# A change to a kernel

A Trainium2 kernel in Tile for eight cores. Each change is traced through the code before it is run; then its result is given, and at the end why.

## The inputs

From the reference program:

~~~python
kernel_name = 'mk_pixart_resid_d1_seqx_r8_b65e8d'
~~~

The reference program's inputs, by name, type and shape, before any split over the cores:

~~~text
x: bfloat16 [4, 512, 128]
ctx_1024: bfloat16 [4, 77, 128]
condB_tau: bfloat16 [4]
fside_BxS2_0: bfloat16 [4, 77]
L0_xcond_Wq: bfloat16 [128, 128]
L0_xcond_bq: bfloat16 [128]
L0_xcond_Wk: bfloat16 [128, 128]
L0_xcond_bk: bfloat16 [128]
L0_xcond_Wv: bfloat16 [128, 128]
L0_xcond_bv: bfloat16 [128]
L0_xcond_Wo: bfloat16 [128, 128]
L0_xcond_bo: bfloat16 [128]
L0_ffn_expert_sel: bfloat16 [64, 128]
L0_ffn_keys: bfloat16 [64, 128, 128]
L0_ffn_values: bfloat16 [64, 128, 128]
~~~

## The kernel

This version passes the check below. Lines that stand in the diff are not repeated here, as marked.

~~~python
import math
import concourse.tile as tile
from concourse import mybir, bass
from concourse.masks import make_identity
from concourse.libnrt import PhysicalAddress, get_dma_mask_from_physical, logical_to_physical_core_id
BF = mybir.dt.bfloat16
F32 = mybir.dt.float32
ACT = mybir.ActivationFunctionType
OP = mybir.AluOpType
AX = mybir.AxisListType
BATCH = ("core_a", "core_b")
KC = 8
NQ = 16
def input_shard_spec():
    return {
        "x": (BATCH, "hbm", None),
        "ctx_1024": (BATCH, None, None),
# ... lines 18 to 261 stand in the diff
                rank = arm.logical % 8
                base = arm.logical - rank
                pd = logical_to_physical_core_id(base, arm.node_id_4, trn_type="TRN2")
                pa = PhysicalAddress.from_phys(pd)
                msk = get_dma_mask_from_physical(arm.pa.phys, pd)
                cc.remote_dma(gath[:, rank], osb[:], remote_sem=recv, pid=pa.pnc, routing_id=pa.rid, dma_engine_mask=msk)
                if rank == 0:
                    tot = 0
                    for r in range(8):
                        pr = logical_to_physical_core_id(base + r, arm.node_id_4, trn_type="TRN2")
                        tot += get_dma_mask_from_physical(pr, pd).bit_count()
                    cc.wait_inc(recv, tot, acquire=[gath[:]])
        ov = out[:].flatten().rearrange("(r p j d) -> p r j d", r=8, p=128, j=2)
        nc.sync.dma_start(out=ov[:, 0:4], in_=gath[:, 0:4])
        nc.scalar.dma_start(out=ov[:, 4:8], in_=gath[:, 4:8])
~~~

## The check

Each version is built for the chip and then run in the instruction-level simulator with its race detector on. The run must end, and the outputs must be finite and agree with the reference within bounds. A version can fail by a data race, a semaphore race, a deadlock, NaN or inf, wrong values, a read of memory that it has not written, or a refusal by the build. The simulator fills memory that was never written with NaN and refuses most reads of bytes that still belong to an earlier tile. Tile gives a tile its slot at its first write; tiles of one tag take their slots in the order in which the code first writes them, while other ready work may be reordered; a deadlock over slots is found when the kernel is built.

## Change 1, to the kernel above

~~~diff
--- before.py
+++ after.py
@@ -18,244 +18,372 @@
         "condB_tau": (BATCH,),
         "fside_BxS2_0": (BATCH, None),
     }
+class Sched:
+    LAT = {"PE": 0.22, "ACT": 0.22, "DVE": 0.14, "POOL": 0.15, "SP": 2.1}
+    def __init__(self):
+        self.ops = []
+    def add(self, eng, dur, fn, deps=(), prio=0.0, lat=None, after=0.0, take=None, free=None):
+        op = dict(eng=eng if isinstance(eng, dict) else {eng: dur}, fn=fn, deps=[d for d in deps if d is not None],
+                  prio=prio, lat=lat, after=after, take=take, free=free, end=None, idx=len(self.ops))
+        self.ops.append(op)
+        return op
+    def run(self, slots):
+        free_at = {}
+        todo = list(self.ops)
+        slot_free = {k: [0.0] * n for k, n in slots.items()}
+        order = []
+        while todo:
+            best = None
+            for op in todo:
+                if any(d["end"] is None for d in op["deps"]):
+                    continue
+                ready = max([op["after"]] + [d["end"] for d in op["deps"]])
+                if op["take"]:
+                    if not slot_free[op["take"]]:
+                        continue
+                    ready = max(ready, min(slot_free[op["take"]]))
+                for e, dur in op["eng"].items():
+                    start = max(ready, free_at.get(e, 0.0))
+                    key = (start, op["prio"], dur, op["idx"])
+                    if best is None or key < best[0]:
+                        best = (key, op, e, dur, start)
+            assert best is not None, "schedule is stuck"
+            _, op, e, dur, start = best
+            free_at[e] = start + dur
+            op["end"] = start + dur + (self.LAT[e] if op["lat"] is None else op["lat"])
+            if op["take"]:
+                s = slot_free[op["take"]]
+                s.remove(min(s))
+            if op["free"]:
+                slot_free[op["free"]].append(op["end"])
+            op["on"] = e
+            op["start"] = start
+            order.append(op)
+            todo.remove(op)
+        order.sort(key=lambda o: o["start"])
+        for op in order:
+            op["fn"](op["on"])
+        return order
 def kernel(tc, ins, outs):
     nc = tc.nc
     out = outs[0]
     SC = 1.0 / math.sqrt(8.0)
+    S = Sched()
+    NSM, NH = 3, 4
     with tc.sbuf_pool(name="sb", bufs=1) as sb, tc.psum_pool(name="pacc", bufs=1) as pacc, \
-            tc.psum_pool(name="ph", bufs=4) as ph, tc.psum_pool(name="psm", bufs=2) as psm:
+            tc.psum_pool(name="ph", bufs=NH) as ph, tc.psum_pool(name="psm", bufs=NSM) as psm:
+        T = {}
         def hbank(name):
-            return ph.tile([128, 512], F32, name=name, tag="h")
+            T[name] = ph.tile([128, 512], F32, name=name, tag="h")
+            return T[name]
         def sbank(name, dt=F32):
-            return psm.tile([128, 512 if dt == F32 else 1024], dt, name=name, tag="s")
+            T[name] = psm.tile([128, 512 if dt == F32 else 1024], dt, name=name, tag="s")
+            return T[name]
+        def row(ap):
+            return ap.rearrange("(a b) -> a b", a=1)
         xs = sb.tile([128, 2, 128], BF, name="xs")
         ctx = sb.tile([77, 128], BF, name="ctx")
         wraw = {n: sb.tile([128, 128], BF, name="w" + n) for n in "qkvo"}
         sel = sb.tile([64, 128], BF, name="sel")
-        b64 = sb.tile([4, 64], BF, name="b64")
-        b128 = sb.tile([2, 128], BF, name="b128")
+        br = {n: sb.tile([1, 256 if n == "o" else 128], BF, name="b" + n) for n in "qkvo"}
         tau = sb.tile([1, 1], BF, name="tau")
         KA = sb.tile([73, 16, 77], BF, name="KA")
-        dl = sb.tile([65, 77], BF, name="dl")
-        nc.sync.dma_start(out=xs[:], in_=ins["x"][0].rearrange("(p j) d -> p j d", j=2))
-        nc.scalar.dma_start(out=ctx[:], in_=ins["ctx_1024"][0])
-        nc.sync.dma_start(out=wraw["k"][:], in_=ins["L0_xcond_Wk"][:])
-        nc.scalar.dma_start(out=wraw["q"][:], in_=ins["L0_xcond_Wq"][:])
-        nc.sync.dma_start(out=b64[0:2, :], in_=ins["L0_xcond_bq"][:].rearrange("(a b) -> a b", a=2))
-        nc.scalar.dma_start(out=b64[2:4, :], in_=ins["L0_xcond_bk"][:].rearrange("(a b) -> a b", a=2))
-        nc.sync.dma_start(out=dl[64:65, :], in_=ins["fside_BxS2_0"][:])
-        nc.scalar.dma_start(out=tau[:], in_=ins["condB_tau"][:].rearrange("(a b) -> a b", a=1))
-        nc.sync.dma_start(out=wraw["v"][:], in_=ins["L0_xcond_Wv"][:])
-        nc.sync.dma_start(out=wraw["o"][:], in_=ins["L0_xcond_Wo"][:])
-        nc.sync.dma_start(out=b128[0:1, :], in_=ins["L0_xcond_bo"][:].rearrange("(a b) -> a b", a=1))
-        nc.sync.dma_start(out=b128[1:2, :], in_=ins["L0_xcond_bv"][:].rearrange("(a b) -> a b", a=1))
-        nc.sync.dma_start(out=sel[:], in_=ins["L0_ffn_expert_sel"][:])
-        kch, vch = [], []
-        for c in range(64 // KC):
-            t = sb.tile([128, KC, 128], BF, name=f"kc{c}")
-            nc.sync.dma_start(out=t[:], in_=ins["L0_ffn_keys"][c * KC:(c + 1) * KC].rearrange("k d e -> d k e"))
-            kch.append(t)
-        for c in range(64 // KC):
-            t = sb.tile([128, KC, 128], BF, name=f"vc{c}")
-            nc.sync.dma_start(out=t[:], in_=ins["L0_ffn_values"][c * KC:(c + 1) * KC].rearrange("k d e -> d k e"))
-            vch.append(t)
-        nc.scalar.preload_act_table_set("natural_log_exp_and_others")
+        kch = [sb.tile([128, KC, 128], BF, name=f"kc{c}") for c in range(64 // KC)]
+        vch = [sb.tile([128, KC, 128], BF, name=f"vc{c}") for c in range(64 // KC)]
         ident = sb.tile([128, 128], BF, name="ident")
-        make_identity(nc, ident[:])
         eps = sb.tile([128, 1], F32, name="eps")
-        nc.gpsimd.memset(eps[:], 1e-5)
         ones = sb.tile([128, 128], BF, name="ones")
-        nc.gpsimd.memset(ones[:], 1.0)
+        mask8 = sb.tile([64, 8], BF, name="mask8")
+        hot8 = sb.tile([73, 16], BF, name="hot8")
         mask = sb.tile([64, 8, 77], BF, name="mask")
-        nc.gpsimd.memset(mask[:], 1.0)
-        nc.gpsimd.affine_select(out=mask[:], in_=mask[:], pattern=[[-8, 8], [0, 77]], compare_op=OP.is_ge,
-                                fill=0.0, base=0, channel_multiplier=1)
-        nc.gpsimd.affine_select(out=mask[:], in_=mask[:], pattern=[[8, 8], [0, 77]], compare_op=OP.is_ge,
-                                fill=0.0, base=7, channel_multiplier=-1)
-        nc.gpsimd.memset(KA[64:73, :, :], 0.0)
-        for g in range(2):
-            nc.gpsimd.affine_select(out=KA[64:73, g * 8:(g + 1) * 8, :], in_=KA[64:73, g * 8:(g + 1) * 8, :],
-                                    pattern=[[-1, 8], [0, 77]], compare_op=OP.not_equal, fill=1.0, base=-1,
-                                    channel_multiplier=1)
-        nc.gpsimd.tensor_copy(KA[64:65, :, :], dl[64:65, :].unsqueeze(1).to_broadcast([1, 16, 77]))
         VA = sb.tile([77, 16, 9], BF, name="VA")
-        nc.gpsimd.memset(VA[:, :, 8:9], 1.0)
         QA = [sb.tile([73, 2, 128], BF, name=f"QA{j}") for j in range(2)]
         NM = [sb.tile([128, 2, 73], BF, name=f"NM{j}") for j in range(2)]
-        for j in range(2):
-            nc.gpsimd.memset(QA[j][64:65, :, :], 1.0)
-            nc.gpsimd.memset(NM[j][:], 0.0)
-            nc.gpsimd.memset(NM[j][:, :, 64:65], 1.0)
         gath = sb.tile([128, 8, 2, 128], BF, name="gath")
-        nc.gpsimd.memset(gath[:], 0.0)
         mv = sb.tile([128, 2, 2], F32, name="mv")
         rstd = sb.tile([128, 2], F32, name="rstd")
         xc = [sb.tile([128, 128], BF, name=f"xc{j}") for j in range(2)]
         xn = [sb.tile([128, 128], BF, name=f"xn{j}") for j in range(2)]
         st = sb.tile([128, 2, 6], F32, name="st")
-        for j in range(2):
-            nc.vector.bn_stats(st[:, j, :], xs[:, j, :])
-            nc.vector.bn_aggr(mv[:, j, :], st[:, j, :])
-        nc.scalar.activation(rstd[:], mv[:, :, 1], ACT.Ln, bias=eps[:])
-        nc.scalar.activation(rstd[:], rstd[:], ACT.Exp, scale=-0.5)
-        for j in range(2):
-            nc.vector.tensor_scalar(xn[j][:], xs[:, j, :], mv[:, j, 0:1], rstd[:, j:j + 1], OP.subtract, OP.mult)
-            nc.vector.tensor_scalar(xc[j][:], xs[:, j, :], mv[:, j, 0:1], None, OP.subtract)
-        ctxT = sb.tile([128, 77], BF, name="ctxT")
-        wT = {n: sb.tile([128, 128], BF, name="wT" + n) for n in "qkvo"}
+        cw = sb.tile([128, 208], BF, name="cw")
+        wT = {n: sb.tile([128, 128], BF, name="wT" + n) for n in "qvo"}
         woC = sb.tile([128, 128], BF, name="woC")
         selT = sb.tile([128, 2, 64], BF, name="selT")
         xnT = [sb.tile([128, 128], BF, name=f"xnT{j}") for j in range(2)]
-        p = sbank("tA", BF)
-        nc.tensor.transpose(p[:, 0:77], ctx[:], ident[0:77, 0:77])
-        nc.tensor.transpose(p[:, 128:256], wraw["k"][:], ident[:])
-        nc.tensor.transpose(p[:, 256:384], wraw["q"][:], ident[:])
-        nc.vector.tensor_copy(ctxT[:], p[:, 0:77])
-        nc.scalar.copy(wT["k"][:], p[:, 128:256])
-        nc.scalar.copy(wT["q"][:], p[:, 256:384])
-        p = sbank("tB", BF)
-        for j in range(2):
-            nc.tensor.transpose(p[:, j * 128:(j + 1) * 128], xn[j][:], ident[:])
-            nc.scalar.copy(xnT[j][:], p[:, j * 128:(j + 1) * 128])
-        bc = sb.tile([2, 128], BF, name="bc")
-        bm = sb.tile([2, 1], F32, name="bm")
-        bqk = sb.tile([64, 4], F32, name="bqk")
-        bvo = sb.tile([128, 3], F32, name="bvo")
-        p = sbank("tC", BF)
-        nc.tensor.transpose(p[0:64, 0:4], b64[:], ident[0:4, 0:4])
-        nc.vector.tensor_copy(bqk[:], p[0:64, 0:4])
-        p = sbank("tau_p")
-        nc.tensor.matmul(p[:, 0:1], ones[0:1, :], tau[:], start=True, stop=True)
-        nc.vector.tensor_copy(bvo[:, 2:3], p[:, 0:1])
-        for g in range(2):
-            p = sbank(f"kp{g}")
-            nc.tensor.matmul(p[0:64, 0:77], wT["k"][:, g * 64:(g + 1) * 64], ctxT[:], start=True, stop=True)
-            nc.vector.scalar_tensor_tensor(KA[0:64, g * 8:(g + 1) * 8, :],
-                                           p[0:64, 0:77].unsqueeze(1).to_broadcast([64, 8, 77]),
-                                           bqk[:, 2 + g:3 + g], mask[:], OP.add, OP.mult)
-        for j in range(2):
-            p = sbank(f"qp{j}")
-            for g in range(2):
-                nc.tensor.matmul(p[0:64, g * 128:(g + 1) * 128], wT["q"][:, g * 64:(g + 1) * 64], xnT[j][:],
-                                 start=True, stop=True)
-                nc.vector.tensor_scalar(QA[j][0:64, g, :], p[0:64, g * 128:(g + 1) * 128], bqk[:, g:g + 1],
-                                        bvo[0:64, 2:3], OP.add, OP.mult)
-        p = sbank("tD", BF)
-        nc.tensor.transpose(p[:, 0:128], wraw["v"][:], ident[:])
-        nc.tensor.transpose(p[:, 128:256], wraw["o"][:], ident[:])
-        nc.tensor.transpose(p[:, 256:320], sel[:], ident[0:64, 0:64])
-        nc.scalar.copy(wT["v"][:], p[:, 0:128])
-        nc.scalar.copy(wT["o"][:], p[:, 128:256])
-        nc.scalar.copy(selT[:, 0, :], p[:, 256:320])
-        nc.scalar.mul(selT[:, 1, :], p[:, 256:320], -1.0)
+        cols = sb.tile([128, 2], F32, name="cols")
+        kb = sb.tile([64, 2, 77], BF, name="kb")
         wm = sb.tile([128, 1], F32, name="wm")
-        p = sbank("vp")
-        nc.tensor.matmul(p[0:77, 0:128], ctxT[:], wT["v"][:], start=True, stop=True)
-        nc.vector.tensor_copy(VA[:, :, 0:8], p[0:77, 0:128].rearrange("s (h e) -> s h e", e=8))
-        nc.vector.tensor_reduce(wm[:], wT["o"][:], AX.X, OP.add)
-        nc.vector.tensor_scalar(wm[:], wm[:], 1.0 / 128, None, OP.mult)
-        nc.vector.tensor_scalar(woC[:], wT["o"][:], wm[:], None, OP.subtract)
-        nc.vector.tensor_reduce(bm[:], b128[:], AX.X, OP.add)
-        nc.vector.tensor_scalar(bm[:], bm[:], 1.0 / 128, None, OP.mult)
-        nc.vector.tensor_scalar(bc[:], b128[:], bm[:], None, OP.subtract)
-        p = sbank("tE", BF)
-        nc.tensor.transpose(p[:, 0:2], bc[:], ident[0:2, 0:2])
-        nc.tensor.transpose(p[:, 2:4], b128[:], ident[0:2, 0:2])
-        nc.vector.tensor_copy(bvo[:, 0:1], p[:, 0:1])
-        nc.vector.tensor_copy(bvo[:, 1:2], p[:, 3:4])
-        acc = [pacc.tile([128, 512], F32, name=f"acc{j}") for j in range(2)]
+        bm = sb.tile([1, 1], F32, name="bm")
+        boC = sb.tile([1, 128], BF, name="boC")
+        acc = pacc.tile([128, 512], F32, name="acc")
         xcT = [sb.tile([128, 128], BF, name=f"xcT{j}") for j in range(2)]
         grow = [sb.tile([1, 64 * 128], BF, name=f"grow{j}") for j in range(2)]
         G = [[sb.tile([128, 16, 128], BF, name=f"G{j}_{c}") for c in range(4)] for j in range(2)]
+        R = [[sb.tile([128, 512], BF, name=f"R{j}_{q}") for q in range(NQ)] for j in range(2)]
+        osb = sb.tile([128, 2, 128], BF, name="osb")
+        ctxT = cw[:, 0:77]
+        def ld(dst, src, prio, dur=0.38, deps=(), lat=2.0, eng="SP"):
+            e = {"SP": nc.sync, "POOL": nc.gpsimd, "ACT": nc.scalar}[eng]
+            return S.add(eng, dur, lambda on: e.dma_start(out=dst, in_=src), deps=deps, prio=prio, lat=lat)
+        l_ctx = ld(ctx[:], ins["ctx_1024"][0], 0)
+        l_wk = ld(wraw["k"][:], ins["L0_xcond_Wk"][:], 1)
+        l_x = ld(xs[:], ins["x"][0].rearrange("(p j) d -> p j d", j=2), 2)
+        l_wq = ld(wraw["q"][:], ins["L0_xcond_Wq"][:], 3)
+        l_tau = ld(tau[:], row(ins["condB_tau"][:]), 4)
+        l_bk = ld(br["k"][:], row(ins["L0_xcond_bk"][:]), 5)
+        l_bq = ld(br["q"][:], row(ins["L0_xcond_bq"][:]), 6)
+        hot = []
+        l_wv = ld(wraw["v"][:], ins["L0_xcond_Wv"][:], 8)
+        l_wo = ld(wraw["o"][:], ins["L0_xcond_Wo"][:], 9)
+        l_k, l_v = [], []
+        l_k.append(ld(kch[0][:], ins["L0_ffn_keys"][0:KC].rearrange("k d e -> d k e"), 10, lat=3.5))
+        l_sel = ld(sel[:], ins["L0_ffn_expert_sel"][:], 11)
+        l_bv = ld(br["v"][:], row(ins["L0_xcond_bv"][:]), 12)
+        l_bo = S.add("SP", 0.38, lambda on: nc.sync.dma_start(
+            out=br["o"][:].rearrange("a (r d) -> a r d", r=2),
+            in_=row(ins["L0_xcond_bo"][:]).unsqueeze(1).to_broadcast([1, 2, 128])), prio=13)
+        for c in range(1, 64 // KC):
+            l_k.append(ld(kch[c][:], ins["L0_ffn_keys"][c * KC:(c + 1) * KC].rearrange("k d e -> d k e"), 14 + c, dur=1.46, lat=2.5))
+        for c in range(64 // KC):
+            l_v.append(ld(vch[c][:], ins["L0_ffn_values"][c * KC:(c + 1) * KC].rearrange("k d e -> d k e"), 30 + c, dur=1.46, lat=2.5))
+        nc.scalar.preload_act_table_set("natural_log_exp_and_others")
+        make_identity(nc, ident[:])
+        nc.gpsimd.memset(ones[:], 1.0)
+        nc.gpsimd.memset(hot8[64:73, :], 0.0)
+        for g in range(2):
+            nc.gpsimd.affine_select(out=hot8[64:73, g * 8:(g + 1) * 8], in_=hot8[64:73, g * 8:(g + 1) * 8], pattern=[[-1, 8]],
+                                    compare_op=OP.not_equal, fill=1.0, base=-1, channel_multiplier=1)
+        nc.gpsimd.memset(mask8[:], 1.0)
+        nc.gpsimd.affine_select(out=mask8[:], in_=mask8[:], pattern=[[-8, 8]], compare_op=OP.is_ge,
+                                fill=0.0, base=0, channel_multiplier=1)
+        nc.gpsimd.affine_select(out=mask8[:], in_=mask8[:], pattern=[[8, 8]], compare_op=OP.is_ge,
+                                fill=0.0, base=7, channel_multiplier=-1)
+        nc.gpsimd.memset(eps[:], 1e-5)
         for j in range(2):
+            nc.gpsimd.memset(QA[j][64:65, :, :], 1.0)
+            nc.gpsimd.memset(NM[j][:], 0.0)
+            nc.gpsimd.memset(NM[j][:, :, 64:65], 1.0)
+        nc.gpsimd.memset(VA[:, :, 8:9], 1.0)
+        nc.gpsimd.memset(gath[:], 0.0)
+        nc.vector.tensor_copy(KA[64:73, :, :], hot8[64:73, :].unsqueeze(2).to_broadcast([9, 16, 77]))
+        nc.scalar.copy(mask[:], mask8[:].unsqueeze(2).to_broadcast([64, 8, 77]))
+        l_dl = S.add("SP", 0.38, lambda on: nc.sync.dma_start(
+            out=KA[64:65, :, :], in_=ins["fside_BxS2_0"][:].unsqueeze(1).to_broadcast([1, 16, 77])), prio=7)
+        def add(eng, dur, fn, deps=(), prio=0.0, **kw):
+            return S.add(eng, dur, lambda on: fn(), deps=deps, prio=prio, **kw)
+        V, A, P = nc.vector, nc.scalar, nc.tensor
+        def f():
+            p = sbank("tA", BF)
+            P.transpose(p[:, 0:77], ctx[:], ident[0:77, 0:77])
+            P.transpose(p[:, 80:208], wraw["k"][:], ident[:])
+        o_cw0 = add("PE", 0.2, f, [l_ctx, l_wk], 0, take="s")
+        o_cw = add("DVE", 0.28, lambda: V.tensor_copy(cw[:], T["tA"][:, 0:208]), [o_cw0], 0, free="s")
+        def f():
+            p = sbank("tQ", BF)
+            P.transpose(p[:, 0:128], wraw["q"][:], ident[:])
+        o = add("PE", 0.11, f, [l_wq], 0.5, take="s")
+        o_wq = add("ACT", 0.25, lambda: A.copy(wT["q"][:], T["tQ"][:, 0:128]), [o], 0.5, free="s")
+        def f():
+            p = sbank("tk")
+            P.matmul(p[:, 256:257], ones[0:1, :], tau[:], start=True, stop=True)
+            for g in range(2):
+                P.matmul(p[0:64, g * 77:(g + 1) * 77], cw[:, 80 + g * 64:80 + (g + 1) * 64], ctxT, start=True, stop=False)
+                P.matmul(p[0:64, g * 77:(g + 1) * 77], br["k"][:, g * 64:(g + 1) * 64], ones[0:1, 0:77], start=False, stop=True)
+        o = add("PE", 0.4, f, [o_cw, l_tau, l_bk], 0, take="s")
+        o_tau = add("DVE", 0.07, lambda: V.tensor_copy(cols[:, 0:1], T["tk"][:, 256:257]), [o], 0)
+        o_kb = add("DVE", 0.23, lambda: V.tensor_scalar(kb[:].rearrange("r g s -> r (g s)"), T["tk"][0:64, 0:154], cols[0:64, 0:1], None, OP.mult),
+                   [o, o_tau], 0, free="s")
+        o_ka = []
+        for g in range(2):
+            o_ka.append(add("DVE", 0.45, lambda g=g: V.tensor_tensor(
+                KA[0:64, g * 8:(g + 1) * 8, :], kb[:, g:g + 1, :].to_broadcast([64, 8, 77]), mask[:], OP.mult), [o_kb], 0.4 + g))
+        o_st = []
+        for j in range(2):
+            o1 = add("DVE", 0.2, lambda j=j: V.bn_stats(st[:, j, :], xs[:, j, :]), [l_x], 0.1)
+            o_st.append(add("DVE", 0.08, lambda j=j: V.bn_aggr(mv[:, j, :], st[:, j, :]), [o1], 0.1))
+        o = add("ACT", 0.25, lambda: A.activation(rstd[:], mv[:, :, 1], ACT.Ln, bias=eps[:]), o_st, 0)
+        o_rs = add("ACT", 0.25, lambda: A.activation(rstd[:], rstd[:], ACT.Exp, scale=-0.5), [o], 0)
+        def f():
+            p = sbank("tV", BF)
+            P.transpose(p[:, 0:128], wraw["v"][:], ident[:])
+        o = add("PE", 0.11, f, [l_wv], 6, take="s")
+        o = add("ACT", 0.25, lambda: A.copy(wT["v"][:], T["tV"][:, 0:128]), [o], 6, free="s")
+        def f():
+            p = sbank("vp")
+            P.matmul(p[0:77, 0:128], ctxT, wT["v"][:], start=True, stop=True)
+        o = add("PE", 0.11, f, [o], 6, take="s")
+        o_va = add("ACT", 0.25, lambda: A.copy(VA[:, :, 0:8], T["vp"][0:77, 0:128].rearrange("s (h e) -> s h e", e=8)), [o], 6, free="s")
+        def f():
+            p = sbank("tO", BF)
+            P.transpose(p[:, 0:128], wraw["o"][:], ident[:])
+        o = add("PE", 0.11, f, [l_wo], 7, take="s")
+        o_wo = add("ACT", 0.25, lambda: A.copy(wT["o"][:], T["tO"][:, 0:128]), [o], 7, free="s")
+        o = add("DVE", 0.2, lambda: V.tensor_reduce(wm[:], wT["o"][:], AX.X, OP.add), [o_wo], 7)
+        o = add("DVE", 0.07, lambda: V.tensor_scalar(wm[:], wm[:], 1.0 / 128, None, OP.mult), [o], 7)
+        o_woC = add("DVE", 0.16, lambda: V.tensor_scalar(woC[:], wT["o"][:], wm[:], None, OP.subtract), [o], 7)
+        o = add("DVE", 0.2, lambda: V.tensor_reduce(bm[:], br["o"][:, 0:128], AX.X, OP.add), [l_bo], 7)
+        o = add("DVE", 0.07, lambda: V.tensor_scalar(bm[:], bm[:], 1.0 / 128, None, OP.mult), [o], 7)
+        o_boC = add("DVE", 0.16, lambda: V.tensor_scalar(boC[:], br["o"][:, 0:128], bm[:], None, OP.subtract), [o], 7)
+        def f():
+            p = sbank("tb")
+            P.matmul(p[:, 0:1], br["v"][:], ones[0:1, 0:1], start=True, stop=True)
+        o = add("PE", 0.11, f, [l_bv], 7, take="s")
+        o_bv = add("DVE", 0.07, lambda: V.tensor_copy(cols[:, 1:2], T["tb"][:, 0:1]), [o], 7, free="s")
+        def f():
+            p = sbank("tS", BF)
+            P.transpose(p[:, 0:64], sel[:], ident[0:64, 0:64])
+        o = add("PE", 0.11, f, [l_sel], 7, take="s")
+        o1 = add("DVE", 0.14, lambda: V.tensor_copy(selT[:, 0, :], T["tS"][:, 0:64]), [o], 7)
+        o_sel = add("DVE", 0.14, lambda: V.tensor_scalar(selT[:, 1, :], T["tS"][:, 0:64], -1.0, None, OP.mult), [o, o1], 7, free="s")
+        o_acc = add("PE", 0.2, lambda: P.matmul(acc[:, 0:256], ones[0:1, :], br["o"][:], start=True, stop=False, skip_group_check=True),
+                    [l_bo], 8)
+        o_xcT, o_G = [], [[], []]
+        for j in range(2):
+            pr = 1.0 + j
+            o_xn = add("DVE", 0.22, lambda j=j: V.tensor_scalar(xn[j][:], xs[:, j, :], mv[:, j, 0:1], rstd[:, j:j + 1], OP.subtract, OP.mult),
+                       [o_rs], 0.2 + j * 0.1)
+            o_xc = add("DVE", 0.16, lambda j=j: V.tensor_scalar(xc[j][:], xs[:, j, :], mv[:, j, 0:1], None, OP.subtract), [o_rs], 7)
+            def f(j=j):
+                p = sbank(f"tx{j}", BF)
+                P.transpose(p[:, 0:128], xn[j][:], ident[:])
+            o = add("PE", 0.11, f, [o_xn], pr, take="s")
+            o_xnT = add("ACT", 0.25, lambda j=j: A.copy(xnT[j][:], T[f"tx{j}"][:, 0:128]), [o], pr, free="s")
+            def f(j=j):
+                p = sbank(f"qp{j}")
+                for g in range(2):
+                    P.matmul(p[0:64, g * 128:(g + 1) * 128], wT["q"][:, g * 64:(g + 1) * 64], xnT[j][:], start=True, stop=False)
+                    P.matmul(p[0:64, g * 128:(g + 1) * 128], br["q"][:, g * 64:(g + 1) * 64], ones[0:1, :], start=False, stop=True)
+            o = add("PE", 0.44, f, [o_xnT, o_wq, l_bq], pr, take="s")
+            o_q = add("ACT", 0.35, lambda j=j: A.copy(QA[j][0:64, :, :].rearrange("r g t -> r (g t)"), T[f"qp{j}"][0:64, 0:256]), [o], pr, free="s")
+            o_red = []
             for b in range(4):
                 g = b // 2
-                s1 = hbank(f"s1_{j}{b}")
-                nc.tensor.matmul(s1[:, 0:308], QA[j][0:65, g, :], KA[0:65, b * 4:(b + 1) * 4, :].rearrange("r h s -> r (h s)"),
-                                 start=True, stop=True)
-                o = 65 + (b % 2) * 4
-                nc.vector.tensor_reduce(NM[j][:, g, o:o + 4], s1[:, 0:308].rearrange("t (h s) -> t h s", s=77),
-                                        AX.X, OP.max, negate=True)
-            p = sbank(f"nmT{j}", BF)
-            for g in range(2):
-                nc.tensor.transpose(p[0:73, g * 128:(g + 1) * 128], NM[j][:, g, :], ident[:])
-                nc.vector.tensor_copy(QA[j][64:73, g, :], p[64:73, g * 128:(g + 1) * 128])
+                def f(j=j, b=b, g=g):
+                    s1 = hbank(f"s1_{j}{b}")
+                    P.matmul(s1[:, 0:308], QA[j][0:65, g, :], KA[0:65, b * 4:(b + 1) * 4, :].rearrange("r h s -> r (h s)"),
+                             start=True, stop=True)
+                o = add("PE", 0.26, f, [o_q, o_ka[g], l_dl], pr, take="h")
+                def f(j=j, b=b, g=g):
+                    c = 65 + (b % 2) * 4
+                    V.tensor_reduce(NM[j][:, g, c:c + 4], T[f"s1_{j}{b}"][:, 0:308].rearrange("t (h s) -> t h s", s=77),
+                                    AX.X, OP.max, negate=True)
+                o_red.append(add("DVE", 0.385, f, [o], pr, free="h"))
+            def f(j=j):
+                p = sbank(f"nmT{j}", BF)
+                for g in range(2):
+                    P.transpose(p[0:73, g * 128:(g + 1) * 128], NM[j][:, g, :], ident[:])
+            o = add("PE", 0.22, f, o_red, pr, take="s")
+            o_nm = add("ACT", 0.3, lambda j=j: A.copy(QA[j][64:73, :, :].rearrange("r g t -> r (g t)"), T[f"nmT{j}"][64:73, 0:256]), [o], pr, free="s")
             PT = sb.tile([77, 16, 128], BF, name=f"PT{j}")
-            av = sbank(f"av{j}")
+            o_e = []
             for b in range(4):
-                s2 = hbank(f"s2_{j}{b}")
-                for i in range(4):
-                    h = b * 4 + i
-                    nc.tensor.matmul(s2[0:77, i * 128:(i + 1) * 128], KA[:, h, :], QA[j][:, b // 2, :], start=True, stop=True)
-                nc.scalar.activation(PT[:, b * 4:(b + 1) * 4, :].rearrange("s h t -> s (h t)"), s2[0:77, :], ACT.Exp, scale=SC)
-                for i in range(4):
-                    h = b * 4 + i
-                    nc.tensor.matmul(av[:, h * 9:(h + 1) * 9], PT[:, h, :], VA[:, h, :], start=True, stop=True)
-            avv = av[:, 0:144].rearrange("t (h e) -> t h e", e=9)
+                def f(j=j, b=b):
+                    s2 = hbank(f"s2_{j}{b}")
+                    for i in range(4):
+                        h = b * 4 + i
+                        P.matmul(s2[0:77, i * 128:(i + 1) * 128], KA[:, h, :], QA[j][:, b // 2, :], start=True, stop=True)
+                o = add("PE", 0.4, f, [o_nm], pr, take="h")
+                o_e.append(add("ACT", 0.478, lambda j=j, b=b, PT=PT: A.activation(
+                    PT[:, b * 4:(b + 1) * 4, :].rearrange("s h t -> s (h t)"), T[f"s2_{j}{b}"][0:77, :], ACT.Exp, scale=SC), [o], pr, free="h"))
+            o_av = []
+            for b in range(4):
+                def f(j=j, b=b, PT=PT):
+                    if b == 0:
+                        sbank(f"av{j}")
+                    for i in range(4):
+                        h = b * 4 + i
+                        P.matmul(T[f"av{j}"][:, h * 9:(h + 1) * 9], PT[:, h, :], VA[:, h, :], start=True, stop=True)
+                o_av.append(add("PE", 0.15, f, [o_e[b], o_va] + o_av, pr, take="s" if b == 0 else None, lat=0.05 if b < 3 else 0.22))
             rc = sb.tile([128, 16], F32, name=f"rc{j}")
             at = sb.tile([128, 16, 8], BF, name=f"at{j}")
-            nc.vector.reciprocal(rc[:], avv[:, :, 8])
-            nc.vector.tensor_tensor(at[:], avv[:, :, 0:8], rc[:].unsqueeze(2).to_broadcast([128, 16, 8]), OP.mult)
-            p = sbank(f"atT_p{j}", BF)
-            nc.tensor.transpose(p[:, 0:128], at[:].rearrange("t h e -> t (h e)"), ident[:])
+            def avv(j=j):
+                return T[f"av{j}"][:, 0:144].rearrange("t (h e) -> t h e", e=9)
+            o = add("DVE", 0.17, lambda j=j, rc=rc, avv=avv: V.reciprocal(rc[:], avv(j)[:, :, 8]), o_av, pr)
+            o = add("DVE", 0.2, lambda j=j, rc=rc, at=at, avv=avv: V.tensor_tensor(
+                at[:], avv(j)[:, :, 0:8], rc[:].unsqueeze(2).to_broadcast([128, 16, 8]), OP.mult), [o], pr, free="s")
+            def f(j=j, at=at):
+                p = sbank(f"tat{j}", BF)
+                P.transpose(p[:, 0:128], at[:].rearrange("t h e -> t (h e)"), ident[:])
+            o = add("PE", 0.11, f, [o], pr, take="s")
             aT = sb.tile([128, 128], BF, name=f"aT{j}")
-            nc.vector.tensor_scalar(aT[:], p[:, 0:128], bvo[:, 1:2], None, OP.add)
-            p = sbank(f"x2p{j}")
-            nc.tensor.matmul(p[:, 0:128], woC[:], aT[:], start=True, stop=False)
-            nc.tensor.matmul(p[:, 0:128], xc[j][:], ident[:], start=False, stop=True)
-            nc.vector.tensor_scalar(xcT[j][:], p[:, 0:128], bvo[:, 0:1], None, OP.add)
+            o_aT = add("DVE", 0.19, lambda j=j, aT=aT: V.tensor_scalar(aT[:], T[f"tat{j}"][:, 0:128], cols[:, 1:2], None, OP.add),
+                       [o, o_bv], pr, free="s")
+            def f(j=j, aT=aT):
+                p = sbank(f"x2p{j}")
+                P.matmul(p[:, 0:128], xc[j][:], ident[:], start=True, stop=False)
+                P.matmul(p[:, 0:128], boC[:], ones[0:1, :], start=False, stop=False)
+                P.matmul(p[:, 0:128], woC[:], aT[:], start=False, stop=True)
+            o_x2 = add("PE", 0.32, f, [o_aT, o_woC, o_boC, o_xc], pr, take="s")
+            o = add("DVE", 0.2, lambda j=j: V.tensor_copy(xcT[j][:], T[f"x2p{j}"][:, 0:128]), [o_x2], pr)
+            o_xcT.append(o)
             sq = sb.tile([128, 128], BF, name=f"sq{j}")
-            nc.scalar.activation(sq[:], p[:, 0:128], ACT.Square, bias=bvo[:, 0:1])
-            lp = sbank(f"lp{j}")
-            nc.tensor.matmul(lp[:, 0:128], xcT[j][:], selT[:].rearrange("d a k -> d (a k)"), start=True, stop=True)
-            nc.tensor.matmul(lp[:, 128:129], sq[:], ones[:, 0:1], start=True, stop=True)
-            nc.tensor.matmul(acc[j][:, 0:128], aT[:], wT["o"][:], start=True, stop=False)
-            nc.tensor.matmul(acc[j][:, 0:128], ident[:], xs[:, j, :], start=False, stop=False)
-            nc.tensor.matmul(acc[j][:, 0:128], ones[0:1, :], b128[0:1, :], start=False, stop=False)
+            o_sq = add("ACT", 0.25, lambda j=j, sq=sq: A.activation(sq[:], T[f"x2p{j}"][:, 0:128], ACT.Square), [o_x2, o], pr, free="s")
+            def f(j=j, sq=sq):
+                lp = sbank(f"lp{j}")
+                P.matmul(lp[:, 0:128], xcT[j][:], selT[:].rearrange("d a k -> d (a k)"), start=True, stop=True)
+                P.matmul(lp[:, 128:129], sq[:], ones[:, 0:1], start=True, stop=True)
+            o_lp = add("PE", 0.2, f, [o_sq, o_xcT[j], o_sel], pr, take="s")
+            def f(j=j, aT=aT):
+                P.matmul(acc[:, j * 128:(j + 1) * 128], aT[:], wT["o"][:], start=False, stop=False, skip_group_check=True)
+                P.matmul(acc[:, j * 128:(j + 1) * 128], ident[:], xs[:, j, :], start=False, stop=False, skip_group_check=True)
+            o_acc = add("PE", 0.22, f, [o_aT, o_wo, o_acc], 20)
             lnv = sb.tile([128, 1], F32, name=f"lnv{j}")
             r2 = sb.tile([128, 1], F32, name=f"r2{j}")
             sg = sb.tile([128, 1], F32, name=f"sg{j}")
             E = sb.tile([128, 64], F32, name=f"E{j}")
             m8 = sb.tile([128, 8], F32, name=f"m8{j}")
             gt = sb.tile([128, 64], BF, name=f"gt{j}")
-            nc.scalar.activation(lnv[:], lp[:, 128:129], ACT.Ln, bias=eps[:], scale=1.0 / 128)
-            nc.scalar.activation(r2[:], lnv[:], ACT.Exp, scale=-0.5)
-            nc.scalar.activation(sg[:], lnv[:], ACT.Exp, scale=0.5)
-            nc.scalar.activation(E[:], lp[:, 64:128], ACT.Exp, scale=r2[:])
-            nc.vector.max(m8[:], lp[:, 0:64])
-            nc.vector.tensor_scalar(E[:], E[:], 1.0, sg[:], OP.add, OP.mult)
-            nc.vector.reciprocal(E[:], E[:])
-            nc.vector.scalar_tensor_tensor(gt[:], lp[:, 0:64], m8[:, 3:4], E[:], OP.is_ge, OP.mult)
-            p = sbank(f"gT_p{j}", BF)
-            nc.tensor.transpose(p[0:64, 0:128], gt[:], ident[:])
             gT = sb.tile([64, 128], BF, name=f"gT{j}")
-            nc.vector.tensor_copy(gT[:], p[0:64, 0:128])
-            nc.scalar.dma_start(out=grow[j][:].rearrange("a (k t) -> a k t", t=128), in_=gT[:])
+            o = add("ACT", 0.24, lambda j=j, lnv=lnv: A.activation(lnv[:], T[f"lp{j}"][:, 128:129], ACT.Ln, bias=eps[:], scale=1.0 / 128), [o_lp], pr)
+            o1 = add("ACT", 0.2, lambda lnv=lnv, r2=r2: A.activation(r2[:], lnv[:], ACT.Exp, scale=-0.5), [o], pr)
+            o2 = add("ACT", 0.2, lambda lnv=lnv, sg=sg: A.activation(sg[:], lnv[:], ACT.Exp, scale=0.5), [o], pr + 0.01)
+            o3 = add("ACT", 0.25, lambda j=j, E=E, r2=r2: A.activation(E[:], T[f"lp{j}"][:, 64:128], ACT.Exp, scale=r2[:]), [o1], pr)
+            om = add("DVE", 0.13, lambda j=j, m8=m8: V.max(m8[:], T[f"lp{j}"][:, 0:64]), [o_lp], pr)
+            o = add("DVE", 0.16, lambda E=E, sg=sg: V.tensor_scalar(E[:], E[:], 1.0, sg[:], OP.add, OP.mult), [o2, o3], pr)
+            o = add("DVE", 0.47, lambda E=E: V.reciprocal(E[:], E[:]), [o], pr)
+            o = add("DVE", 0.2, lambda j=j, gt=gt, m8=m8, E=E: V.scalar_tensor_tensor(gt[:], T[f"lp{j}"][:, 0:64], m8[:, 3:4], E[:], OP.is_ge, OP.mult),
+                    [o, om], pr, free="s")
+            def f(j=j, gt=gt):
+                p = sbank(f"tg{j}", BF)
+                P.transpose(p[0:64, 0:128], gt[:], ident[:])
+            o = add("PE", 0.11, f, [o], pr, take="s")
+            o = add("DVE", 0.13, lambda j=j, gT=gT: V.tensor_copy(gT[:], T[f"tg{j}"][0:64, 0:128]), [o], pr, free="s")
+            o = S.add("POOL", 0.1, lambda on, j=j, gT=gT: nc.scalar.dma_start(out=grow[j][:].rearrange("a (k t) -> a k t", t=128), in_=gT[:]), [o], pr, lat=2.5)
             for c in range(4):
-                nc.gpsimd.partition_broadcast(G[j][c][:].rearrange("p k t -> p (k t)"),
-                                              grow[j][:, c * 2048:(c + 1) * 2048], channels=128)
-        R = [[sb.tile([128, 512], BF, name=f"R{j}_{q}") for q in range(NQ)] for j in range(2)]
-        osb = sb.tile([128, 2, 128], BF, name="osb")
+                o = add("POOL", 1.374, lambda j=j, c=c: nc.gpsimd.partition_broadcast(
+                    G[j][c][:].rearrange("p k t -> p (k t)"), grow[j][:, c * 2048:(c + 1) * 2048], channels=128), [o], pr, lat=0.15)
+                o_G[j].append(o)
         def kslice(ch, k):
             return ch[k // KC][:, k % KC, :]
+        PEQ = 0.27
+        o_last = [None, None]
+        o_fin = []
         for j in range(2):
             for q in range(NQ):
-                h = hbank(f"h{j}_{q}")
-                for i in range(4):
-                    nc.tensor.matmul(h[:, i * 128:(i + 1) * 128], kslice(kch, q * 4 + i), xcT[j][:], start=True, stop=True)
-                if q % 4 == 3:
-                    nc.vector.tensor_scalar(R[j][q][:], h[:], 0.0, None, OP.max)
-                else:
-                    nc.scalar.activation(R[j][q][:], h[:], ACT.Relu)
-        for j in range(2):
-            for q in range(NQ):
-                g = G[j][q // 4][:, (q % 4) * 4:(q % 4) * 4 + 4, :].rearrange("p k t -> p (k t)")
-                nc.vector.tensor_tensor(R[j][q][:], R[j][q][:], g, OP.mult)
-                for i in range(4):
-                    k = q * 4 + i
-                    nc.tensor.matmul(acc[j][:, 0:128], R[j][q][:, i * 128:(i + 1) * 128], kslice(vch, k),
-                                     start=False, stop=(k == 63))
-            nc.vector.tensor_copy(osb[:, j, :], acc[j][:, 0:128])
+                def f(j=j, q=q):
+                    h = hbank(f"h{j}_{q}")
+                    for i in range(4):
+                        P.matmul(h[:, i * 128:(i + 1) * 128], kslice(kch, q * 4 + i), xcT[j][:], start=True, stop=True)
+                o = add("PE", PEQ, f, [o_xcT[j], l_k[q * 4 // KC]], 30 + j * 20 + q, take="h")
+                def f(on, j=j, q=q):
+                    if on == "ACT":
+                        A.activation(R[j][q][:], T[f"h{j}_{q}"][:], ACT.Relu)
+                    else:
+                        V.tensor_scalar(R[j][q][:], T[f"h{j}_{q}"][:], 0.0, None, OP.max)
+                o = S.add({"ACT": 0.478, "DVE": 0.6}, None, f, [o], 30 + j * 20 + q, free="h")
+                def f(j=j, q=q):
+                    g = G[j][q // 4][:, (q % 4) * 4:(q % 4) * 4 + 4, :].rearrange("p k t -> p (k t)")
+                    V.tensor_tensor(R[j][q][:], R[j][q][:], g, OP.mult)
+                o = add("DVE", 0.335, f, [o, o_G[j][q // 4]], 22 + j + q / 100)
+                def f(j=j, q=q):
+                    for i in range(4):
+                        k = q * 4 + i
+                        P.matmul(acc[:, j * 128:(j + 1) * 128], R[j][q][:, i * 128:(i + 1) * 128], kslice(vch, k),
+                                 start=False, stop=(k == 63), skip_group_check=True)
+                o_last[j] = add("PE", PEQ, f, [o, l_v[q * 4 // KC], o_acc, o_last[j]], 75 + j * 20 + q)
+            o_fin.append(add("DVE", 0.2, lambda j=j: V.tensor_copy(osb[:, j, :], acc[:, j * 128:(j + 1) * 128]), [o_last[j]], 0))
+        with tc.manual_schedule():
+            order = S.run({"s": NSM, "h": NH})
         with tc.collective(replica_groups=[list(range(8))], shared_outs=[gath[:]], sems=1) as cc:
             (recv,) = cc.sems
             for arm in tc.SwitchCoreId([mybir.EngineType.Pool], n=512):
~~~

### Trace

1. Hunks, in the diff's order.
 - `class Sched`: host code that orders closures by simulated start time, with slot counts for "s" and "h".
 - Pools: `pacc` goes from two `acc` tiles to one, `ph` stays at 4, `psm` goes from 2 to 3. `T` maps names to PSUM tiles.
 - Biases become `br[n]` rows; `b64`, `b128`, `dl`, `bqk`, `bvo`, `bc` go. `hot8`, `mask8`, `cw`, `cols`, `kb`, `boC` arrive.
 - Loads are queued through `ld`; `KA[64:73]` is filled from `hot8`, then `KA[64:65]` by DMA.
 - `tA` holds the ctx and Wk transposes, copied in one piece to `cw`.
 - `tk` holds tau and K with bias; tau moves from Q to K.
 - Q, AV, x2, gate and FFN become closures. `acc` is shared by j=0 and j=1, with `skip_group_check=True`.
 - The order is emitted under `tc.manual_schedule()`; the collective is unchanged.

2. `Sched.run`. Each trip picks the smallest `start` among ready ops. A newly ready op starts no earlier than a dependency's `end`, which is above that dependency's `start`. Starts therefore never decrease, and `order.sort` is stable. Every closure is emitted after its dependencies, so `T["tA"]` exists before `o_cw` reads it. A take waits for `min(slot_free)`, filled when a freeing op is scheduled, so a new tile is emitted after the old tile's last listed reader.

3. Do takes and frees match? `tA`→`o_cw`, `tQ`→`o_wq`, `tk`→`o_kb` (after `o_tau`), `tS`→`o_sel` (after `o1`), `x2p`→`o_sq` (after the xcT copy), `lp`→`gt` (after Ln, r2, E and max through its chain), and `av`→`at` (its take at b=0, with b=1..3 chained by `+ o_av`). All match. The dependency `o_va` of `av` finishes before the take, so no later "s" take is needed inside it. Could `tat0` and `tat1` wait for `o_bv`, whose `tb` needs a slot? Those two fill two of three slots, and other holders release without `tb`. No cycle.

4. Banks: `acc` 1 + "h" 4 + "s" 3 = 8 banks of 2 KiB. [128,512] F32 and [128,1024] BF are each exactly one bank. It fits.

5. Closures. `add` wraps `fn` as a parameter, so each call keeps its own; loop closures bind `j`, `b`, `g`, `PT`, `E`, `gt` and the like as defaults, and `avv=avv` carries its own. The FFN `f(on, j, q)` receives the engine. No late binding changes a tile.

6. Shared `acc`. The first matmul is `acc[:, 0:256]` with `ones[0:1,:]` and `br["o"]` [1,256], `start=True`. `br["o"]` holds bo twice through the `[1, 2, 128]` broadcast. Every later matmul has `start=False` and is ordered after it through `o_acc`. The Trainium skill's PSUM page says `first_mm` clears the bits of the whole bank and a matmul without it adds where a bit is set; the 256 columns are set once, so both halves accumulate. `osb[:, 0, :]` reads the bank while j=1 matmuls may follow; under Tile's bank tracking, a same-bank pair of two engines within one tensor is serialized.

7. `tk`. Tau goes to column 256, then g=0 (start, bias with stop), then g=1. A later `start=True` clears bits, not data, and each earlier group is complete. `tensor_scalar` reads [0:64, 0:154], all of it written by 2×77 columns. The result is (k+bk)·tau, where the old code had (q+bq)·tau, so the product is unchanged.

8. `KA`. `hot8[64:73]` has rows 65..72 one-hot and row 64 zero; the DVE copy covers all nine rows, then the DMA writes row 64, ordered by Tile's write tracking. `kb*mask` fills rows 0..63. QA row 64 is 1 before s1, and the `nmT` copy writes 64:73 with column 64 of NM equal to 1. Complete.

9. x2: `xc`^T plus `boC`^T·ones plus `woC`^T·aT gives [feature, token]; `boC` is centred by `bm`. `cols[:,1]` is bv as a column. Shapes are [1,128] against [1,128] and legal.

10. `tA`, with real columns. The writes are:
 `P.transpose(p[:, 0:77], ctx[:], ident[0:77, 0:77])` and `P.transpose(p[:, 80:208], wraw["k"][:], ident[:])`.
 The read is `V.tensor_copy(cw[:], T["tA"][:, 0:208])`, and `cw` is [128, 208]. Who writes columns 77, 78 and 79 of the bank? The two transposes name 0..76 and 80..207. The Trainium skill's PSUM page says a 2-byte transpose writes two slots as one word, and an odd count zeroes the half-word after the last element: that can cover column 77, as the partner of 76. Columns 78 and 79 form the next word, bytes 156..159, and no instruction writes it.

11. Could an earlier user of that bank have filled them? `tA` has the highest priority, on `l_ctx` and `l_wk`, the first two SP loads. `tQ` waits for the fourth load, and `tk` waits for `o_cw` itself. So `tA` is first in the "s" tag and its bank is fresh; an older tile's bytes would be refused in any case. The old code copied `p[:, 0:77]` and `p[:, 128:256]` separately, so its gap was never read.

12. Does the value matter downstream? `ctxT = cw[:, 0:77]` and the K weights start at column 80, so columns 77..79 of `cw` are never used. Arithmetic stays clean; only the copy itself reads bytes not written. The check names such a read as a failure by itself.

13. Other wide reads: `qp` 0:256, `nmT` [64:73, 0:256], `s2` [0:77, 0:512], `av` 0:144, `lp` 0:129 and `tS` 0:64 are all fully written. The gap in `tA` is the only one.

14. Weighing. Scheduling, slots, bank use and algebra close. The insides of `tc.manual_schedule()` are not printed. The DVE copy of `tA` reads 78..79 unwritten on every schedule and early in the run. The forecast is a read of never-written PSUM; the remaining doubt is whether the simulator objects to NaN that is copied and then ignored.

Verdict before the run: it reads memory that it has not written, or goes out of bounds (chance of passing: 27 in 100).

### Result

The version read memory that it had not written, or went out of bounds.

~~~text
concourse.bass_interp.WorkerFailure: Worker process crashed during simulation: 1 (exit code 1), 2 (exit code 1), 3 (exit code 1), 4 (exit code 1), 5 (exit code 1), 6 (exit code 1), 7 (exit code 1), 8 (exit code 1)
Worker 1 raised RuntimeError: Attempt to read data for psum tensor tA_274 (id: 2) accessed memory that's partially uninitialized
(The other workers' errors are in this exception's `raised`, and on stderr.)
~~~

## Trying a fix

Step 10 found this: the message's "psum tensor tA_274" is the tile "tA", and "partially uninitialized" fits columns 78 and 79 inside the copied 0:208. The copy must skip the gap; moving the second transpose to column 77 would start it inside a word.

~~~diff
--- before.py
+++ after.py
@@ -178,5 +178,8 @@
             P.transpose(p[:, 80:208], wraw["k"][:], ident[:])
         o_cw0 = add("PE", 0.2, f, [l_ctx, l_wk], 0, take="s")
-        o_cw = add("DVE", 0.28, lambda: V.tensor_copy(cw[:], T["tA"][:, 0:208]), [o_cw0], 0, free="s")
+        def f():
+            V.tensor_copy(cw[:, 0:77], T["tA"][:, 0:77])
+            V.tensor_copy(cw[:, 80:208], T["tA"][:, 80:208])
+        o_cw = add("DVE", 0.28, f, [o_cw0], 0, free="s")
         def f():
             p = sbank("tQ", BF)
~~~

Each copy reads only columns that one transpose wrote, and later matmuls read `cw` only at 0:77 and 80:208. Both copies sit in one closure before the slot is released, and no tile or bank is added. The remaining risk is a fault the early stop hid: the shared `acc` bank, where `start=True` is issued once, the manual order against the race detector, or values near the gate threshold. None shows in the printed lines. Chance of passing: 83 in 100.

The patched version passed the check.

The run confirms that with the read split in two, the version passes and no second fault shows; the patched version was not run on a chip. The patch cures the fault: the three unnamed columns are no longer read, and no order is added between engines. It gives up the single wide copy of the ctx and Wk transposes: DVE now issues two copies, still before the slot is freed. The sentence before the patch that "The copy must skip the gap" is too strong: with Wk transposed into columns 0..127, ctx into 128..204 and the slices of `cw` moved to match, one copy of 0:205 would meet no gap. That layout was not run.

## Why change 1 failed

The rule comes from the check's statement and the message: a copy out of PSUM may read only written bytes, whether or not its values are used later.

The kernel before the change copied `p[:, 0:77]` and `p[:, 128:256]` separately, so its gap was never read.

A chip would only copy, by the PSUM page, a zero into column 77 of `cw` and stale bits into columns 78 and 79; no result depends on them.

The trace in hindsight. The forecast was right. Steps 10 and 12 decided it and hold. The result settles the doubt left in step 14: the simulator refuses the read itself, although the values go unused. Step 14 also left the inside of `tc.manual_schedule()` open, which the patched version, using it too, settles for this check.

To carry over. When separate reads of a tile are merged into one wide read, check that every column in its span has been written, since a gap between blocks is read too. Either close the gap in the layout, write it, or keep the reads apart.
